# A change to a kernel

A Trainium2 kernel in raw Bass. Each change is traced through the code before it is run; then its result is given, and at the end why.

## The inputs

From the reference program:

~~~python
kernel_name = 'mk_decoder_postln_d1_seqx_r4_299f48'
~~~

The reference program's inputs, by name, type and shape:

~~~text
x: float32 [8, 512, 256]
ctx_1024: float32 [8, 64, 256]
L0_attn_ln_g: float32 [256]
L0_attn_ln_b: float32 [256]
L0_attn_W_in: float32 [1024, 256]
L0_attn_conv_w: float32 [512, 4]
L0_attn_conv_b: float32 [512]
L0_attn_W_x: float32 [48, 512]
L0_attn_W_dt: float32 [512, 16]
L0_attn_dt_bias: float32 [512]
L0_attn_A_log: float32 [512, 16]
L0_attn_D: float32 [512]
L0_attn_W_out: float32 [256, 512]
L0_xattn_Wq: float32 [256, 256]
L0_xattn_Wk: float32 [256, 256]
L0_xattn_Wv: float32 [256, 256]
L0_xattn_gru_wih: float32 [768, 256]
L0_xattn_gru_whh: float32 [768, 256]
L0_xattn_gru_bih: float32 [768]
L0_xattn_gru_bhh: float32 [768]
L0_xattn_slot_norm_w: float32 [256]
L0_xattn_input_norm_w: float32 [256]
L0_ffn_W_fc: float32 [1024, 256]
L0_ffn_W_proj: float32 [256, 1024]
~~~

## The kernel

This version passes the check below. Parts that the changes do not touch are left out, as marked.

~~~python
from contextlib import ExitStack
import numpy as np
import concourse.bass as bass
from concourse import mybir
F32 = mybir.dt.float32
BF16 = mybir.dt.bfloat16
ALU = mybir.AluOpType
ACT = mybir.ActivationFunctionType
AX = mybir.AxisListType
P = 128
BATCH, L, E = 8, 512, 256
DIN, NS, DTR, KC = 512, 16, 16, 4
M = 64
F = 4 * E
NI = 3
ET, DT, FT, TT = E // P, DIN // P, F // P, L // P
BC = 2 * NS
PAIRS = NS // 2
GROUPS = DT * PAIRS
LAG = 2
SCALE = float(E) ** -0.5
LN_EPS, RMS_EPS = 1e-5, 1e-6
BETA, THRESHOLD, STEPS = 0.9, 1.0, 5
HR = 4
DR = 3
HB = 3
Q = 32
def spike_points():
    one, beta = np.float32(THRESHOLD), np.float32(BETA)
    def spikes(y):
        mem, n = np.float32(0.0), 0
        for _ in range(STEPS):
            mem = beta * mem + y - one * np.float32(mem > one)
            n += int(mem > one)
        return n
# ... lines 36 to 43 left out
LN_EXP = "natural_log_exp_and_others"
COLS = {}
# ... lines 46 to 50 left out
NCOLS = _at
COUNTS = """
# ... lines 53 to 55 left out
op_full res_done post_stat post_aggr post_ve post_rs post_norm post_full hT_loaded
c_sq c_ve c_rs c_norm x_full pnT_ready g_ready vw_ready sq_ready lnss_done rsb_done mx_done sc_done ex_done
rz_done cs_eps rc_done an_done trz_ready r_ready z_ready zh_done v1_done n_ready nz_done h_done
xs_done x2_stat x2_aggr x2_ve x2_rs x2_norm x2T_ready
f_full unit_read f_sq fd_full spike x2_kept out_res out_stat out_aggr out_ve out_rs out_shift out_norm
xin_load xres_load ctx_load out_store
""".split()
def decoder_layer(nc, bc_dram, x, ctx_in, cols_d, w_inT, w_xT, w_dtT, w_outT, wq_d, wk_d, wv_d, wihT, whhT, w_fcT, w_prT, out):
    with ExitStack() as ctx:
        def sb(name, shape, dt=F32):
            return ctx.enter_context(nc.sbuf_tensor(name, shape, dt))
        def ps(name, shape):
            return ctx.enter_context(nc.psum_tensor(name, shape, F32))
# ... lines 69 to 72 left out
        whh = sb("whh", [P, ET, 3 * E])
        wvih = sb("wvih", [P, ET, 3 * E])
        mqk = sb("mqk", [P, ET, E])
        w_fc = sb("w_fc", [P, ET, F])
        w_pr = sb("w_pr", [P, FT, E])
        cols = sb("cols", [P, NCOLS])
        neg_a = sb("neg_a", [P, DT * NS])
        half_b = sb("half_b", [P, 6])
        half_d = sb("half_d", [P, DT])
        g_scale = sb("g_scale", [P, ET])
        ident = sb("ident", [P, P])
        ones = sb("ones", [P, M])
        mhalf = sb("mhalf", [P, TT])
        rms_eps = sb("rms_eps", [P, 1])
# ... lines 87 to 96 left out
        xin = sb("xin", [P, TT, E])
# ... lines 98 to 101 left out
        cb = sb("cb", [P, NS, L])
        bb = sb("bb", [P, HB, 2, L])
        x1 = sb("x1", [P, TT, E])
        hT = sb("hT", [P, ET, L])
        x2 = sb("x2", [P, TT, E])
        x2_old = sb("x2_old", [P, TT, E])
        x2T = sb("x2T", [P, ET, L])
        xs = sb("xs", [P, 4, 2 * L])
        tr, tz, zh, nn = (xs[:, j, :] for j in range(4))
        one_z = uth[:].rearrange("p c t -> p (c t)")
        y_sb = sb("y_sb", [P, 2 * L])[:]
        reg_m = sb("reg_m", [P, 4 * L])
# ... lines 114 to 116 left out
        cnt = sb("cnt", [P, 2 * L], BF16)[:]
        st = sb("st", [P, 2 * L])
        sc, rt = st[0:M, 0:L], st[0:M, L:2 * L]
        xn = st[:].rearrange("p (i e) -> p i e", e=E)
        ex = sb("ex", [2 * M, L])
        sums = sb("sums", [2 * M, 2])
        rc = sb("rc", [P, TT])
        gT = sb("gT", [P, ET, M])
        pnT = sb("pnT", [P, ET, M])
        vw = sb("vw", [2 * M, 3 * P])
        ctxt = sb("ctxt", [M, E])
        small = sb("small", [M, 8])
        stats = {n: (sb(f"{n}_st", [P, TT, 6]), sb(f"{n}_mv", [P, TT, 2]), sb(f"{n}_var", [P, TT]),
                     sb(f"{n}_rstd", [P, TT])) for n in ("next", "post", "x2", "out")}
        shift = {n: sb(f"{n}_sh", [P, TT]) for n in ("next", "out")}
        pb = ps("pb", [P, 4, L])
        py = ps("py", [P, L])
        pc = ps("pc", [P, L])
        px = ps("px", [P, 2, L])
        g_banks = (px[:, 0, :], px[:, 1, :], pb[:, 3, :])
        gate_bank = (g_banks[1], g_banks[2], g_banks[0], g_banks[1])
        cand_bank = (g_banks[2], g_banks[0])
        XR = 11
        dt_banks = (pb[:, 0, :], pc[:], py[:], pb[:, 3, :])
        u_banks = (px[:, 0, :], px[:, 1, :], pb[:, 3, :], px[:, 0, :])
        def x2T_bank(e, mamba):
            return (pb[:, 0, :], py[:])[e] if mamba else px[:, e, :]
        def op_bank(i2):
            return pb[:, 1 + i2 // 2, (i2 % 2) * E:(i2 % 2 + 1) * E]
        s = {n: ctx.enter_context(nc.semaphore(n)) for n in COUNTS}
        first_x_in = ctx.enter_context(nc.semaphore("first_x_in"))
        late_weights_in = ctx.enter_context(nc.semaphore("late_weights_in"))
        weights_in = ctx.enter_context(nc.semaphore("weights_in"))
        consts_done = ctx.enter_context(nc.semaphore("consts_done"))
        params_done = ctx.enter_context(nc.semaphore("params_done"))
        setup_full = ctx.enter_context(nc.semaphore("setup_full"))
        setup_copied = ctx.enter_context(nc.semaphore("setup_copied"))
        a_done = ctx.enter_context(nc.semaphore("a_done"))
        arrived = ctx.enter_context(nc.semaphore("arrived"))
        resumed = ctx.enter_context(nc.semaphore("resumed"))
        go = ctx.enter_context(nc.semaphore("go"))
        def col(name, j):
            return cols[:, COLS[name].start + j:COLS[name].start + j + 1]
        def tokens(dram, b):
            return dram[bass.ds(b, 1)].rearrange("a (i p) e -> (a p) i e", p=P)
        wq, wk, wv = (xs[:, 0:2, :].rearrange("p a (b t) -> p (a b) t", b=2)[:, j, :].rearrange("p (k n) -> p k n", k=ET) for j in range(3))
        wih = xs[:, 2:4, :].rearrange("p a t -> p (a t)")[:, 0:ET * 3 * E].rearrange("p (k n) -> p k n", k=ET)
        def pair(half, q):
            return bc_dram[half, 2 * q:2 * q + 2, :].rearrange("n t -> (n t)").partition_broadcast(P)
        def k_rows(w):
            return w.rearrange("(k p) n -> p k n", p=P)
# ... lines 168 to 170 left out
        MERGE_SLOT = 10
        CTX_AT = 4
        ROUNDS_AT = (0, 10, 20)
        GATES_AT = (3, 4, 7, 8)
        UNITS_AT = (9, 11, 12, 13, 14, 15, 16, 17, 19, 20, 22, 23, 24, 25, 27, 28)
        STORE_AT = 11
        block = ctx.enter_context(nc.Block())
        def meet(eng, nxt):
            eng.drain().then_inc(arrived, 1)
            eng.wait_ge(go, nxt)
            eng.sem_inc(resumed, 1)
        def iterations(eng, body):
            for i in range(3):
                body(i, True, i >= 1, i >= 2, False)
            with eng.Fori(3, BATCH) as i:
                body(i, True, True, True, True)
            for i in range(BATCH, BATCH + 3):
                body(i, False, i == BATCH, i <= BATCH + 1, True)
        SLOTS = GROUPS + LAG + 1
        SPIKE_AT = spike_points()
        SPIKE_OPS = STEPS + 1
        UPS = FT // 2
        def chunk_end(g):
            c, r = divmod(g - LAG, PAIRS)
            return c - 1 if 1 <= c <= DT and r == 0 else None
        plan = {}
        ENGINES = ("pe", "act", "dve", "pool")
        def place(position, *steps, on=ENGINES):
            for engine in on:
                plan.setdefault((engine, position), []).extend(steps)
# ... lines 201 to 209 left out
            for position, step in ((("mid", b + 2), ("score", k)), (("mid", b + 3), ("soft", k)), (b + 3, ("recol", k)), (("mid", b + 4), ("renorm", k)),
                                   (("mid", b + 7), ("hold", k))):
                place(position, step, on=("dve",))
            for position, step in ((b + 6, ("keep", k)), (b + 7, ("cand", k))):
                place(position, step, on=("pool",))
        place("start", ("ctx", 0), ("spike", 0), ("ctx_norm",))
        place("head", ("ctx", 1), ("ctx", 2), ("ctx", 3), on=("pe",))
        place("head", ("ctx", 1), on=("act",))
        for n in range(1, SPIKE_OPS):
            place("head", ("spike", n), on=("dve",))
        place(0, ("ctx", 2), ("ctx", 3), ("rest",), on=("act",))
        place(1, ("sp_exp",), on=("act",))
        place(2, ("sp_ln",), on=("act",))
        place(4, ("out_stats",))
# ... lines 224 to 227 left out
        for position, (half, name, j) in zip(UNITS_AT, units):
# ... lines 229 to 249 left out
        SPIKE_STEPS = ("spike", "out_stats", "out_shift", "out_norm")
        FFN_STEPS = ("up", "down", "keep_x2")
        MAMBA_STEPS = ("next_stats", "next_shift", "next_norm", "turn", "u", "conv", "uth", "ugate", "sp_exp", "sp_ln", "dt", "rest", "zed")
# ... lines 253 to 270 left out
        def _(sp_):
# ... lines 272 to 291 left out
            def body(i, mamba, slots, ffn, spikes):
                waits = []
                if mamba:
                    sp_.dma_start(xin[:], tokens(x, (i + 1) % BATCH)).then_inc(s["xin_load"], 16)
                    waits += ["xin_load", "ctx_load"]
                    for g in range(GROUPS):
                        q = g % PAIRS
                        if g >= HB:
                            sp_.wait_ge(s["mul_done"], g - HB + 1)
                        sp_.dma_start(bb[:, g % HB].rearrange("p n t -> p (n t)"), pair(0, q)).then_inc(s[f"b_in{g % HB}"], 16)
                        if g == CTX_AT:
                            if slots:
                                sp_.wait_ge(s["pnT_ready"], 2)
                            sp_.dma_start(ctxt[:], ctx_in[bass.ds(i, 1)].rearrange("a m e -> (a m) e")).then_inc(s["ctx_load"], 16)
                        if g == STORE_AT and spikes:
                            store_out(i)
                        if g < PAIRS:
                            sp_.dma_start(cb[:, 2 * q:2 * q + 2, :].rearrange("p n t -> p (n t)"), pair(1, q)).then_inc(s[f"cb_in{q}"], 16)
                if spikes:
                    if not mamba:
                        store_out(i)
                    waits += ["out_store"]
                if mamba:
                    if slots:
                        sp_.wait_ge(s["h_done"], NI)
                    else:
                        sp_.wait_ge(s["scan_done"], GROUPS)
                    sp_.dma_start(xres, tokens(x, i)).then_inc(s["xres_load"], 16)
                    waits += ["xres_load"]
                    keep_rows()
                for w in waits:
                    sp_.wait_ge(s[w], 16)
                sp_.wait_ge(arrived, 4)
                sp_.sem_clear(range(s[COUNTS[0]].num, s[COUNTS[-1]].num + 1))
                sp_.sem_clear(arrived)
                sp_.sem_inc(go, 1)
            iterations(sp_, body)
        @block.gpsimd
        def _(pool):
            pool.memset(ones[:], 1.0).then_inc(consts_done, 1)
            pool.memset(mhalf[:], -0.5).then_inc(consts_done, 1)
            pool.memset(rms_eps[:], RMS_EPS).then_inc(consts_done, 1)
            pool.memset(ident[:], 0.0).then_inc(consts_done, 1)
            pool.memset(d_a[:, :, :, 0:1], 0.0).then_inc(consts_done, 1)
            pool.wait_ge(consts_done, 5)
            pool.affine_select(out=ident[:], in_=ident[:], compare_op=ALU.not_equal, fill=1.0, base=0,
                               pattern=[[-1, P]], channel_multiplier=1).then_inc(consts_done, 1)
            def rstd(name):
                pool.wait_ge(s[f"{name}_ve"], 1)
                pool.tensor_tensor(stats[name][3][:], stats[name][2][:], mhalf[:], ALU.pow).then_inc(s[f"{name}_rs"], 1)
            rstd("next")
            meet(pool, 1)
            def slot_step(step, k=0, j=0, back=0, ffn=False, spikes=False, mamba=False, slots=False):
                if (step, k) == ("ctx", 0):
                    pool.wait_ge(s["c_ve"], 1)
                    pool.tensor_tensor(small[:, 2:3], small[:, 1:2], mhalf[0:M, 0:1], ALU.pow).then_inc(s["c_rs"], 1)
                elif step == "keep":
                    pool.wait_ge(s["z_ready"], 2 * k + 1)
                    pool.tensor_tensor(zh, tz, hT[:].rearrange("p a t -> p (a t)"), ALU.mult).then_inc(s["zh_done"], 1)
                elif step == "cand":
                    pool.wait_ge(s["n_ready"], ET * (k + 1))
                    pool.wait_ge(s["z_ready"], 2 * k + 2)
                    pool.tensor_tensor(nn, nn, one_z, ALU.mult).then_inc(s["nz_done"], 1)
                    pool.wait_ge(s["nz_done"], k + 1)
                    pool.wait_ge(s["zh_done"], k + 1)
                    pool.tensor_tensor(hT[:].rearrange("p a t -> p (a t)"), nn, zh, ALU.add).then_inc(s["h_done"], 1)
                elif (step, k) == ("final", 1):
                    rstd("x2")
                elif step == "out_stats":
                    rstd("out")
                elif step == "next_stats":
                    rstd("next")
                elif step == "dt":
                    step_size(k)
            def step_size(c):
                pool.wait_ge(s["sp_ln"], c + 1)
                pool.tensor_tensor(dt[:, c], dt[:, c], sp[:, c], ALU.add).then_inc(s["dt_ready"], 1)
            def body(i, mamba, slots, ffn, spikes):
                def filler(position):
                    take("pool", position, slot_step, mamba, slots, ffn, spikes)
                filler("start")
                if mamba:
                    step_size(0)
                for g in range(SLOTS):
                    if mamba and g < GROUPS:
                        q = g % PAIRS
                        pool.wait_ge(s["scan_done"], g + 1)
                        pool.wait_ge(s[f"cb_in{q}"], 16)
                        pool.tensor_tensor(h[:, g % HR], h[:, g % HR], cb[:, 2 * q:2 * q + 2], ALU.mult).then_inc(s["hc_done"], 1)
                    if mamba and chunk_end(g) is not None:
                        c = chunk_end(g)
                        pool.wait_ge(s["ypost_done"], c + 1)
                        pool.tensor_tensor(yv[:, c], yv[:, c], sz[:, c], ALU.mult).then_inc(s["yz_done"], 1)
                    filler(g)
                if mamba:
                    rstd("post")
                meet(pool, i + 2)
            iterations(pool, body)
        @block.tensor
        def _(pe):
            def merge_weights():
                pe.wait_ge(late_weights_in, 16 * len(late_loads))
                for e1 in range(ET):
                    for d in range(ET):
                        mm = pe.matmul(px[:, e1, 0:E], wk[:, d, e1 * P:(e1 + 1) * P], wq[:, d, :], start=(d == 0), stop=(d == ET - 1))
                mm.then_inc(setup_full, 1)
                for e1 in range(ET):
                    pe.wait_ge(setup_copied, e1 + 1)
                    for j in range(2):
                        for d in range(ET):
                            mm = pe.matmul(px[:, j, 0:384], wv[:, d, e1 * P:(e1 + 1) * P], wih[:, d, j * 384:(j + 1) * 384],
                                           start=(d == 0), stop=(d == ET - 1))
                    mm.then_inc(setup_full, 1)
# ... lines 405 to 418 left out
            def x_proj():
                pe.wait_ge(s["u_ready"], DT)
                for c in range(DT):
                    mm = pe.matmul(px[:, 1, :], w_x[:, c], u2[:, c], start=(c == 0), stop=(c == DT - 1))
                mm.then_inc(s["xproj_full"], 1)
# ... lines 424 to 426 left out
            for c in range(DT):
                u_proj(c)
            pe.wait_ge(params_done, 3)
            x_proj()
            meet(pe, 1)
            def slot_step(step, k=0, j=0, back=0, ffn=False, spikes=False, mamba=False, slots=False):
                if step == "ctx":
                    if k == 1:
                        pe.wait_ge(s["c_norm"], 1)
                        for e in range(ET):
                            mm = pe.transpose(px[:, 0, e * M:(e + 1) * M], ctxt[:, e * P:(e + 1) * P], ident[0:M, 0:M])
                        mm.then_inc(s["x_full"], 1)
                    if k == 2:
                        pe.wait_ge(s["pnT_ready"], 2)
                        for e in range(ET):
                            for d in range(ET):
# ... lines 443 to 545 left out
            def out_proj(c):
                for i2 in range(TT):
                    mm = pe.matmul(op_bank(i2), yv[:, c, i2 * P:(i2 + 1) * P], w_out[:, c], start=(c == 0 and i2 % 2 == 0), stop=(c == DT - 1),
                                   skip_group_check=True)
                    if c == DT - 1:
                        mm.then_inc(s["op_full"], 1)
# ... lines 552 to 596 left out
            def body(i, mamba, slots, ffn, spikes):
                def filler(position):
                    take("pe", position, slot_step, mamba, slots, ffn, spikes)
                if mamba:
                    dt_proj()
                filler("start")
                filler("head")
                for g in range(SLOTS):
                    if mamba:
                        if chunk_end(g) is not None:
                            y_back(chunk_end(g), reads_before_slot(g) if ffn else 0)
                        if LAG <= g < GROUPS + LAG:
                            hsum(g - LAG)
                        if g == MERGE_SLOT and not slots:
                            merge_weights()
                    filler(g)
                filler("end")
                if mamba:
                    pe.wait_ge(s["scan_done"], GROUPS)
                    pe.wait_ge(s["yz_done"], DT - 1)
                    for c in range(DT - 1):
                        out_proj(c)
                filler("late")
                if mamba:
                    pe.wait_ge(s["yz_done"], DT)
                    out_proj(DT - 1)
                    x_proj()
                    pe.wait_ge(s["post_norm"], TT)
                    if slots:
                        pe.wait_ge(s["x2T_ready"], ET)
                    for e in range(ET):
                        for i2 in range(TT):
                            mm = pe.transpose((pc, py)[e][:, i2 * P:(i2 + 1) * P], x1[:, i2, e * P:(e + 1) * P], ident[:])
                        mm.then_inc(s["post_full"], 1)
                meet(pe, i + 2)
            iterations(pe, body)
        @block.scalar
        def _(act):
            def merge_weights():
                act.wait_ge(setup_full, 1)
                act.activation(mqk[:], px[:, :, 0:E], ACT.Copy).then_inc(setup_copied, 1)
                for e1 in range(ET):
                    act.wait_ge(setup_full, 2 + e1)
                    act.activation(wvih[:, e1, :].rearrange("p (j n) -> p j n", n=384), px[:, :, 0:384], ACT.Copy).then_inc(setup_copied, 1)
            act.wait_ge(weights_in, 16 * len(loads))
            act.activation(neg_a[:], cols[:, COLS["A_log"]], ACT.Exp).then_inc(a_done, 1)
            def shifted(name, src, dst):
                act.wait_ge(s[f"{name}_shift"], 1)
                for i2 in range(TT):
                    act.activation(dst[:, i2], src[:, i2], ACT.Identity, scale=stats[name][3][:, i2:i2 + 1],
                                   bias=shift[name][:, i2:i2 + 1]).then_inc(s[f"{name}_norm"], 1)
            def next_copies():
                for e in range(ET):
# ... lines 650 to 660 left out
            def keep_bc():
                act.wait_ge(s["xproj_full"], 1)
                act.activation(xp, px[:, 1, :], ACT.Copy).then_inc(s["bc_kept"], 1)
# ... lines 664 to 674 left out
            meet(act, 1)
            def softplus_parts(c):
                act.wait_ge(s["pre_full"], 1 + c)
                act.activation(dt[:, c], dt_banks[c], ACT.Relu, bias=col("dt_bias", c))
                act.activation(sp[:, c], dt_banks[c], ACT.Abs, bias=col("dt_bias", c)).then_inc(s["sp_abs"], 1)
            def slot_step(step, k=0, j=0, back=0, ffn=False, spikes=False, mamba=False, slots=False):
                if step == "rest":
                    softplus_parts(2)
                    softplus_parts(3)
                    return
                if step == "ctx":
                    if k == 0:
                        act.activation(sc[:, 0:E], ctxt[:], ACT.Square, accum_out=small[:, 0:1]).then_inc(s["c_sq"], 1)
                    if k == 1:
                        act.wait_ge(s["x_full"], 1)
                        for e in range(ET):
                            act.activation(pnT[:, e], px[:, 0, e * M:(e + 1) * M], ACT.Copy, scale=col("input_w", e)).then_inc(s["pnT_ready"], 1)
                    if k == 2:
                        act.wait_ge(s["x_full"], 2)
                        for e in range(ET):
                            act.activation(gT[:, e], px[:, 1, e * M:(e + 1) * M], ACT.Copy, scale=g_scale[:, e:e + 1]).then_inc(s["g_ready"], 1)
                    if k == 3:
                        for j in range(2):
# ... lines 698 to 775 left out
            def body(i, mamba, slots, ffn, spikes):
                def filler(position):
                    take("act", position, slot_step, mamba, slots, ffn, spikes)
                filler("start")
                if mamba or slots:
                    act.preload_act_table_set(LN_EXP)
                if mamba:
                    softplus_parts(0)
                    act.wait_ge(s["sp_abs"], 1)
                    act.activation(sp[:, 0], sp[:, 0], ACT.Exp, scale=-1.0).then_inc(s["sp_exp"], 1)
                    act.wait_ge(s["sp_exp"], 1)
                    act.activation(sp[:, 0], sp[:, 0], ACT.Ln, bias=1.0).then_inc(s["sp_ln"], 1)
                    softplus_parts(1)
                filler("head")
                def decay(g):
                    c, n = g // PAIRS, 2 * (g % PAIRS)
                    if g % PAIRS == 0:
                        act.wait_ge(s["dt_ready"], c + 1)
                    if g >= DR:
                        act.wait_ge(s["scan_done"], g - DR + 1)
                    for j in range(2):
                        ins = act.activation(d_a[:, g % DR, j, 1:], dt[:, c, 1:], ACT.Exp, scale=neg_a[:, c * NS + n + j:c * NS + n + j + 1])
                    ins.then_inc(s["da_ready"], 1)
                for g in range(SLOTS):
                    if mamba:
                        if g == 0:
                            decay(0)
                            decay(1)
                        if g + 2 < GROUPS:
                            decay(g + 2)
                        if g > LAG and (g - LAG) % PAIRS == PAIRS - 1:
                            c = (g - LAG) // PAIRS
                            act.wait_ge(s["hsum_done"], PAIRS * (c + 1))
                            act.wait_ge(s["dt_ready"], DT)
                            act.activation(yv[:, c], py[:], ACT.Copy).then_inc(s["yt_ready"], 1)
                        if g == MERGE_SLOT and not slots:
                            merge_weights()
                    filler(g)
                filler("end")
                if mamba:
                    keep_bc()
                    for e in range(ET):
                        act.wait_ge(s["post_full"], e + 1)
                        act.activation(hT[:, e], (pc, py)[e][:], ACT.Copy).then_inc(s["hT_loaded"], 1)
                meet(act, i + 2)
            iterations(act, body)
        @block.vector
        def _(dve):
            def norm_stats(name, src):
                st, mv, var, _ = stats[name]
                for i2 in range(TT):
                    dve.bn_stats(st[:, i2], src[:, i2]).then_inc(s[f"{name}_stat"], 1)
                dve.wait_ge(s[f"{name}_stat"], TT)
                for i2 in range(TT):
                    dve.bn_aggr(mv[:, i2], st[:, i2]).then_inc(s[f"{name}_aggr"], 1)
                dve.wait_ge(s[f"{name}_aggr"], TT)
                dve.tensor_scalar(var[:], mv[:, :, 1], LN_EPS, None, ALU.add).then_inc(s[f"{name}_ve"], 1)
            def norm_apply(name, src, dst):
                _, mv, _, rstd = stats[name]
                dve.wait_ge(s[f"{name}_rs"], 1)
                for i2 in range(TT):
                    dve.tensor_scalar(dst[:, i2], src[:, i2], mv[:, i2, 0:1], rstd[:, i2:i2 + 1], ALU.subtract,
                                      ALU.mult).then_inc(s[f"{name}_norm"], 1)
            def norm_shift(name):
                dve.wait_ge(s[f"{name}_rs"], 1)
# ... lines 841 to 861 left out
            dve.tensor_tensor(half_b[:], cols[:, COLS["bih"]], cols[:, COLS["bhh"]], ALU.add).then_inc(params_done, 1)
# ... lines 863 to 921 left out
                    dve.tensor_scalar(rc[:], px[:, 0, 0:TT], RMS_EPS, None, ALU.add).then_inc(s["cs_eps"], 1)
# ... lines 923 to 926 left out
                    dve.scalar_tensor_tensor(ex[:], ex[:], sums[:, 1:2], px[:, 0, :], ALU.mult, ALU.mult).then_inc(s["an_done"], 1)
# ... lines 928 to 931 left out
                        dve.scalar_tensor_tensor(cand_bank[j2], cand_bank[j2], col("bhh", 4 + j2), tr[:, j2 * L:(j2 + 1) * L], ALU.add,
                                                 ALU.mult).then_inc(s["v1_done"], 1)
# ... lines 934 to 958 left out
            def body(i, mamba, slots, ffn, spikes):
                def filler(position):
                    take("dve", position, slot_step, mamba, slots, ffn, spikes)
                filler("start")
                filler("head")
                def step_input(c):
                    dve.wait_ge(s["dt_ready"], c + 1)
                    dve.tensor_tensor(pb[:, 0, :], dt[:, c], u2[:, c], ALU.mult).then_inc(s["dtu_ready"], 1)
                def mul(g):
                    c = g // PAIRS
                    dve.wait_ge(s[f"b_in{g % HB}"], 16 * (g // HB + 1))
                    if g % PAIRS == 0:
                        dve.wait_ge(s["dtu_ready"], c + 1)
                    if g:
                        dve.wait_ge(s["scan_done"], g)
                    dve.tensor_tensor(pb[:, 1:3, :], bb[:, g % HB], pb[:, 0:1, :].to_broadcast([P, 2, L]),
                                      ALU.mult).then_inc(s["mul_done"], 1)
                def scan(g):
                    dve.wait_ge(s["da_ready"], g + 1)
                    dve.wait_ge(s["mul_done"], g + 1)
                    if g >= HR:
                        dve.wait_ge(s["hsum_done"], g - HR + 1)
                    dve.tensor_tensor_scan(h2[:, g % HR], d_a2[:, g % DR], pb[:, 1:3, :].rearrange("p a t -> p (a t)"), 0.0,
                                           ALU.mult, ALU.add).then_inc(s["scan_done"], 1)
                for g in range(SLOTS):
                    if mamba:
                        if g == 0:
                            step_input(0)
                            mul(0)
                        if g < GROUPS:
                            scan(g)
                    filler(("mid", g))
                    if mamba:
                        if g < GROUPS - PAIRS and g % PAIRS == PAIRS - 1:
                            step_input(g // PAIRS + 1)
                        if g + 1 < GROUPS:
                            mul(g + 1)
                        if chunk_end(g) is not None:
                            c = chunk_end(g)
                            dve.wait_ge(s["yback_full"], c + 1)
                            dve.scalar_tensor_tensor(yv[:, c], u2[:, c], half_d[:, c:c + 1], pc[:], ALU.mult, ALU.add).then_inc(s["ypost_done"], 1)
                        if g == MERGE_SLOT and not slots:
                            dve.wait_ge(late_weights_in, 16 * len(late_loads))
                            dve.tensor_scalar(w_out[:], w_out[:], 0.5, None, ALU.mult)
                    filler(g)
                filler("end")
                if mamba:
                    dve.wait_ge(s["xres_load"], 16)
                    for i2 in range(TT):
                        dve.wait_ge(s["op_full"], 2 * (i2 // 2) + 2)
                        dve.scalar_tensor_tensor(xres[:, i2], xres[:, i2], 2.0, op_bank(i2), ALU.mult, ALU.add).then_inc(s["res_done"], 1)
                    dve.wait_ge(s["res_done"], TT)
                    norm_stats("post", xres)
                filler("post")
                if mamba:
                    norm_apply("post", xres, x1)
                meet(dve, i + 2)
            iterations(dve, body)
def kernel(**inputs):
    import numpy as np
    import concourse.bacc as bacc
    from concourse.bass_utils import run_bass_kernel_spmd
    def rows(a, n):
        a = np.asarray(a).reshape(n, P, -1)
        return a.transpose(1, 0, 2).reshape(P, -1)
# ... lines 1024 to 1042 left out
    args = [nc.dram_tensor(k, a.shape, F32, kind="ExternalInput").ap() for k, a in arrays.items()]
    out = nc.dram_tensor("x_out", (BATCH, L, E), F32, kind="ExternalOutput").ap()
    bc_dram = nc.dram_tensor("bc_rows", (2, NS, L), F32, kind="Internal").ap()
# ... lines 1046 to 1049 left out
~~~

## The check

Each version is built for the chip and then run in the instruction-level simulator with its race detector on. The run must end, and the outputs must be finite and agree with the reference within bounds. A version can fail by a data race, a semaphore race, a deadlock, NaN or inf, wrong values, a read of memory that it has not written, or a refusal by the build. The simulator fills memory that was never written with NaN and refuses most reads of bytes that still belong to an earlier tile.

## Change 1, to the kernel above

~~~diff
--- before.py
+++ after.py
@@ -59,6 +59,10 @@
 xs_done x2_stat x2_aggr x2_ve x2_rs x2_norm x2T_ready
 f_full unit_read f_sq fd_full spike x2_kept out_res out_stat out_aggr out_ve out_rs out_shift out_norm
 xin_load xres_load ctx_load out_store
+""".split()
+LAST = """
+e_up e_relu e_hid e_y e_spike e_res e_stat e_aggr e_var e_rstd e_shift e_norm e_store
+q_hT q_norm q_col q_spread q_gate q_cand_h q_cand_x q_sq q_h q_x2 q_x2T q_copied
 """.split()
 def decoder_layer(nc, bc_dram, x, ctx_in, cols_d, w_inT, w_xT, w_dtT, w_outT, wq_d, wk_d, wv_d, wihT, whhT, w_fcT, w_prT, out):
     with ExitStack() as ctx:
@@ -128,7 +132,7 @@
         small = sb("small", [M, 8])
         stats = {n: (sb(f"{n}_st", [P, TT, 6]), sb(f"{n}_mv", [P, TT, 2]), sb(f"{n}_var", [P, TT]),
                      sb(f"{n}_rstd", [P, TT])) for n in ("next", "post", "x2", "out")}
-        shift = {n: sb(f"{n}_sh", [P, TT]) for n in ("next", "out")}
+        shift = {n: sb(f"{n}_sh", [P, TT]) for n in ("next", "post", "out")}
         pb = ps("pb", [P, 4, L])
         py = ps("py", [P, L])
         pc = ps("pc", [P, L])
@@ -144,6 +148,7 @@
         def op_bank(i2):
             return pb[:, 1 + i2 // 2, (i2 % 2) * E:(i2 % 2 + 1) * E]
         s = {n: ctx.enter_context(nc.semaphore(n)) for n in COUNTS}
+        s.update({n: ctx.enter_context(nc.semaphore(n)) for n in LAST})
         first_x_in = ctx.enter_context(nc.semaphore("first_x_in"))
         late_weights_in = ctx.enter_context(nc.semaphore("late_weights_in"))
         weights_in = ctx.enter_context(nc.semaphore("weights_in"))
@@ -174,18 +179,28 @@
         GATES_AT = (3, 4, 7, 8)
         UNITS_AT = (9, 11, 12, 13, 14, 15, 16, 17, 19, 20, 22, 23, 24, 25, 27, 28)
         STORE_AT = 11
+        hid_last = cb[:, 0:FT, :]
+        y_last = (y_sb, pb[:, 0:2, :].rearrange("p a t -> p (a t)"), pb[:, 2:4, :].rearrange("p a t -> p (a t)"))
+        x2_last = (x2_old, x2, xin)
+        sum_last = (reg_m[:, 0:2 * L], bb[:, 0].rearrange("p n t -> p (n t)"), bb[:, 1].rearrange("p n t -> p (n t)"))
+        out_last = (reg_m[:, 2 * L:4 * L], bb[:, 2].rearrange("p n t -> p (n t)"), dt[:, 0:2, :].rearrange("p c t -> p (c t)"))
+        norm_last = ("out", "next", "post")
+        up_last = (pc, py)
+        cand_last = (pb[:, 2, :], g_banks[2])
+        HALF = TT // 2
+        def blocks(tile, i2):
+            return tile[:, i2 * E:(i2 + 1) * E]
         block = ctx.enter_context(nc.Block())
         def meet(eng, nxt):
             eng.drain().then_inc(arrived, 1)
             eng.wait_ge(go, nxt)
             eng.sem_inc(resumed, 1)
-        def iterations(eng, body):
+        def iterations(eng, body, drain):
             for i in range(3):
                 body(i, True, i >= 1, i >= 2, False)
             with eng.Fori(3, BATCH) as i:
                 body(i, True, True, True, True)
-            for i in range(BATCH, BATCH + 3):
-                body(i, False, i == BATCH, i <= BATCH + 1, True)
+            drain()
         SLOTS = GROUPS + LAG + 1
         SPIKE_AT = spike_points()
         SPIKE_OPS = STEPS + 1
@@ -213,8 +228,8 @@
             for position, step in ((b + 6, ("keep", k)), (b + 7, ("cand", k))):
                 place(position, step, on=("pool",))
         place("start", ("ctx", 0), ("spike", 0), ("ctx_norm",))
-        place("head", ("ctx", 1), ("ctx", 2), ("ctx", 3), on=("pe",))
-        place("head", ("ctx", 1), on=("act",))
+        place("head", ("load",), ("ctx", 1), ("ctx", 2), ("ctx", 3), on=("pe",))
+        place("head", ("load",), ("ctx", 1), on=("act",))
         for n in range(1, SPIKE_OPS):
             place("head", ("spike", n), on=("dve",))
         place(0, ("ctx", 2), ("ctx", 3), ("rest",), on=("act",))
@@ -325,7 +340,14 @@
                 sp_.sem_clear(range(s[COUNTS[0]].num, s[COUNTS[-1]].num + 1))
                 sp_.sem_clear(arrived)
                 sp_.sem_inc(go, 1)
-            iterations(sp_, body)
+            def drain():
+                for r, b in enumerate(range(BATCH - 3, BATCH)):
+                    for half in range(2):
+                        sp_.wait_ge(s["e_norm"], TT * r + HALF * (half + 1))
+                        sp_.dma_start(out[b].rearrange("(i p) e -> p i e", p=P)[:, half * HALF:(half + 1) * HALF],
+                                      out_last[r][:, half * L:(half + 1) * L].rearrange("p (i e) -> p i e", e=E)).then_inc(s["e_store"], 16)
+                sp_.wait_ge(s["e_store"], 16 * 6)
+            iterations(sp_, body, drain)
         @block.gpsimd
         def _(pool):
             pool.memset(ones[:], 1.0).then_inc(consts_done, 1)
@@ -386,7 +408,23 @@
                 if mamba:
                     rstd("post")
                 meet(pool, i + 2)
-            iterations(pool, body)
+            def drain():
+                def rstd_last(r, half):
+                    at = slice(half * HALF, (half + 1) * HALF)
+                    pool.wait_ge(s["e_var"], 2 * r + half + 1)
+                    pool.tensor_tensor(stats[norm_last[r]][3][:, at], stats[norm_last[r]][2][:, at], mhalf[:, at], ALU.pow).then_inc(s["e_rstd"], 1)
+                slot_step("ctx", 0)
+                for half in range(2):
+                    rstd_last(0, half)
+                slot_step("keep", 0)
+                slot_step("keep", 1)
+                for half in range(2):
+                    rstd_last(1, half)
+                slot_step("keep", 2)
+                rstd("x2")
+                for half in range(2):
+                    rstd_last(2, half)
+            iterations(pool, body, drain)
         @block.tensor
         def _(pe):
             def merge_weights():
@@ -430,9 +468,16 @@
             x_proj()
             meet(pe, 1)
             def slot_step(step, k=0, j=0, back=0, ffn=False, spikes=False, mamba=False, slots=False):
+                if step == "load":
+                    for e in range(ET):
+                        for i2 in range(TT):
+                            mm = pe.transpose(px[:, e, i2 * P:(i2 + 1) * P], x1[:, i2, e * P:(e + 1) * P], ident[:])
+                        mm.then_inc(s["post_full"], 1)
+                    return
                 if step == "ctx":
                     if k == 1:
                         pe.wait_ge(s["c_norm"], 1)
+                        pe.wait_ge(s["hT_loaded"], ET)
                         for e in range(ET):
                             mm = pe.transpose(px[:, 0, e * M:(e + 1) * M], ctxt[:, e * P:(e + 1) * P], ident[0:M, 0:M])
                         mm.then_inc(s["x_full"], 1)
@@ -621,15 +666,110 @@
                     pe.wait_ge(s["yz_done"], DT)
                     out_proj(DT - 1)
                     x_proj()
-                    pe.wait_ge(s["post_norm"], TT)
-                    if slots:
-                        pe.wait_ge(s["x2T_ready"], ET)
+                meet(pe, i + 2)
+            def drain():
+                def up(r, f):
+                    if f >= 2 or r:
+                        pe.wait_ge(s["e_relu"], FT * r + f - 1)
+                    if r and f == 0:
+                        pe.wait_ge(s["q_copied"], ET)
                     for e in range(ET):
-                        for i2 in range(TT):
-                            mm = pe.transpose((pc, py)[e][:, i2 * P:(i2 + 1) * P], x1[:, i2, e * P:(e + 1) * P], ident[:])
-                        mm.then_inc(s["post_full"], 1)
-                meet(pe, i + 2)
-            iterations(pe, body)
+                        mm = pe.matmul(up_last[f % 2][:], w_fc[:, e, f * P:(f + 1) * P], x2T[:, e], start=(e == 0), stop=(e == ET - 1))
+                    mm.then_inc(s["e_up"], 1)
+                def down(r, i2):
+                    if i2 == 0:
+                        pe.wait_ge(s["e_hid"], FT * (r + 1))
+                    for f in range(FT):
+                        mm = pe.matmul(blocks(y_last[r + 1], i2), hid_last[:, f, i2 * P:(i2 + 1) * P], w_pr[:, f],
+                                       start=(f == 0), stop=(f == FT - 1))
+                    mm.then_inc(s["e_y"], 1)
+                def norms(k):
+                    if k == 0:
+                        pe.wait_ge(s["vw_ready"], 2)
+                    for e in range(ET):
+                        pe.wait_ge(s["q_sq"], ET * k + e + 1)
+                        pe.matmul(px[0:M, 0, :], gT[:, e], hT[:, e], start=(e == 0), stop=(e == ET - 1))
+                        mm = pe.matmul(px[M:2 * M, 0, :], ones[:, 0:M], nn[:, e * L:(e + 1) * L], start=(e == 0), stop=(e == ET - 1))
+                    mm.then_inc(s["q_norm"], 1)
+                def gate_h(k, j):
+                    if j == 0 and k:
+                        pe.wait_ge(s["trz_ready"], 4 * k)
+                    if j == 1 and k:
+                        pe.wait_ge(s["n_ready"], ET * k)
+                    if j >= 2:
+                        pe.wait_ge(s["trz_ready"], 4 * k + j - 1)
+                    for e in range(ET):
+                        pe.matmul(gate_bank[j], whh[:, e, j * P:(j + 1) * P], hT[:, e], start=(e == 0), stop=False)
+                def gate_x(k, j):
+                    rows = slice((j % 2) * M, (j % 2 + 1) * M)
+                    pe.matmul(gate_bank[j], vw[rows, (j // 2) * P:(j // 2 + 1) * P], ex[rows], start=False, stop=True).then_inc(s["q_gate"], 1)
+                def cand_h(k, j):
+                    if j:
+                        pe.wait_ge(s["trz_ready"], 4 * k + 2)
+                    for e in range(ET):
+                        mm = pe.matmul(cand_last[j], whh[:, e, (4 + j) * P:(5 + j) * P], hT[:, e], start=(e == 0), stop=(e == ET - 1))
+                    mm.then_inc(s["q_cand_h"], 1)
+                def cand_x(k, j):
+                    pe.wait_ge(s["v1_done"], ET * k + j + 1)
+                    rows = slice(j * M, (j + 1) * M)
+                    pe.matmul(cand_last[j], vw[rows, 2 * P:3 * P], ex[rows], start=False, stop=True, skip_group_check=True).then_inc(s["q_cand_x"], 1)
+                def colsum(k):
+                    pe.wait_ge(s["ex_done"], 2 * k + 1)
+                    pe.wait_ge(s["rz_done"], k + 1)
+                    for b in range(TT):
+                        mm = pe.matmul(px[:, 0, b:b + 1], ex[0:M, b * P:(b + 1) * P], sums[0:M, 1:2], start=True, stop=True)
+                    mm.then_inc(s["q_col"], 1)
+                def spread(k):
+                    pe.wait_ge(s["rc_done"], k + 1)
+                    for b in range(TT):
+                        mm = pe.matmul(px[:, 0, b * P:(b + 1) * P], rc[:, b:b + 1].to_broadcast([P, P]), ident[:], start=True, stop=True)
+                    mm.then_inc(s["q_spread"], 1)
+                def third(k, fill):
+                    norms(k)
+                    gate_h(k, 0)
+                    gate_h(k, 1)
+                    if k:
+                        fill[0]()
+                    colsum(k)
+                    cand_h(k, 0)
+                    spread(k)
+                    fill[1]()
+                    pe.wait_ge(s["an_done"], k + 1)
+                    gate_x(k, 0)
+                    gate_x(k, 1)
+                    gate_h(k, 2)
+                    gate_x(k, 2)
+                    cand_h(k, 1)
+                    gate_h(k, 3)
+                    gate_x(k, 3)
+                    cand_x(k, 0)
+                    cand_x(k, 1)
+                    fill[2]()
+                slot_step("load")
+                up(0, 0)
+                slot_step("ctx", 1)
+                slot_step("ctx", 2)
+                up(0, 1)
+                slot_step("ctx", 3)
+                third(0, (lambda: None, lambda: None, lambda: (up(0, 2), up(0, 3))))
+                third(1, (lambda: (up(0, 4), up(0, 5)), lambda: None, lambda: (up(0, 6), up(0, 7))))
+                third(2, (lambda: down(0, 0), lambda: down(0, 1), lambda: (down(0, 2), down(0, 3))))
+                pe.wait_ge(s["q_h"], ET * NI)
+                for i2 in range(TT):
+                    for e in range(ET):
+                        o = (i2 % 2) * E + e * P
+                        mm = pe.transpose(px[:, i2 // 2, o:o + P], hT[:, e, i2 * P:(i2 + 1) * P], ident[:])
+                mm.then_inc(s["q_hT"], 1)
+                pe.wait_ge(s["x2_norm"], TT)
+                for e in range(ET):
+                    for i2 in range(TT):
+                        mm = pe.transpose(px[:, e, i2 * P:(i2 + 1) * P], x2_last[2][:, i2, e * P:(e + 1) * P], ident[:])
+                    mm.then_inc(s["q_x2T"], 1)
+                for f in range(FT):
+                    up(1, f)
+                for i2 in range(TT):
+                    down(1, i2)
+            iterations(pe, body, drain)
         @block.scalar
         def _(act):
             def merge_weights():
@@ -678,6 +818,11 @@
                 act.activation(dt[:, c], dt_banks[c], ACT.Relu, bias=col("dt_bias", c))
                 act.activation(sp[:, c], dt_banks[c], ACT.Abs, bias=col("dt_bias", c)).then_inc(s["sp_abs"], 1)
             def slot_step(step, k=0, j=0, back=0, ffn=False, spikes=False, mamba=False, slots=False):
+                if step == "load":
+                    for e in range(ET):
+                        act.wait_ge(s["post_full"], e + 1)
+                        act.activation(hT[:, e], px[:, e, :], ACT.Copy).then_inc(s["hT_loaded"], 1)
+                    return
                 if step == "rest":
                     softplus_parts(2)
                     softplus_parts(3)
@@ -814,11 +959,68 @@
                 filler("end")
                 if mamba:
                     keep_bc()
+                meet(act, i + 2)
+            def drain():
+                def norm_out(r, half):
+                    name = norm_last[r]
+                    act.wait_ge(s["e_shift"], 2 * r + half + 1)
+                    for i2 in range(half * HALF, (half + 1) * HALF):
+                        act.activation(blocks(out_last[r], i2), blocks(sum_last[r], i2), ACT.Identity, scale=stats[name][3][:, i2:i2 + 1],
+                                       bias=shift[name][:, i2:i2 + 1]).then_inc(s["e_norm"], 1)
+                def relu(r, *fs):
+                    for f in fs:
+                        if r and f == 0:
+                            act.wait_ge(s["e_y"], TT * r)
+                        act.wait_ge(s["e_up"], FT * r + f + 1)
+                        act.activation(hid_last[:, f], up_last[f % 2][:], ACT.Relu).then_inc(s["e_relu"], 1)
+                def squares(k):
                     for e in range(ET):
-                        act.wait_ge(s["post_full"], e + 1)
-                        act.activation(hT[:, e], (pc, py)[e][:], ACT.Copy).then_inc(s["hT_loaded"], 1)
-                meet(act, i + 2)
-            iterations(act, body)
+                        if k:
+                            act.wait_ge(s["q_h"], ET * (k - 1) + e + 1)
+                        act.activation(nn[:, e * L:(e + 1) * L], hT[:, e], ACT.Square).then_inc(s["q_sq"], 1)
+                def gate(k, j):
+                    act.wait_ge(s["q_gate"], 4 * k + j + 1)
+                    act.activation(xs[:, j // 2, (j % 2) * L:(j % 2 + 1) * L], gate_bank[j], ACT.Tanh, scale=0.5,
+                                   bias=half_b[:, j:j + 1]).then_inc(s["trz_ready"], 1)
+                act.preload_act_table_set(LN_EXP)
+                slot_step("load")
+                slot_step("ctx", 0)
+                squares(0)
+                slot_step("ctx", 1)
+                relu(0, 0)
+                slot_step("ctx", 2)
+                relu(0, 1)
+                slot_step("ctx", 3)
+                for k in range(NI):
+                    if k:
+                        act.preload_act_table_set(LN_EXP)
+                        squares(k)
+                    act.wait_ge(s["q_norm"], k + 1)
+                    act.activation(rt, px[M:2 * M, 0, :], ACT.Ln, scale=1.0 / E, bias=rms_eps[M:2 * M, :]).then_inc(s["lnss_done"], 1)
+                    act.wait_ge(s["lnss_done"], k + 1)
+                    act.activation(rt, rt, ACT.Exp, scale=-0.5).then_inc(s["rsb_done"], 1)
+                    slot_step("weigh", k)
+                    relu(0, *((), (4, 5), ())[k])
+                    gate(k, 0)
+                    gate(k, 1)
+                    slot_step("reset", k)
+                    gate(k, 2)
+                    gate(k, 3)
+                    slot_step("keep", k)
+                    for j in range(ET):
+                        act.wait_ge(s["q_cand_x"], ET * k + j + 1)
+                        act.activation(nn[:, j * L:(j + 1) * L], cand_last[j], ACT.Tanh, bias=col("bih", 4 + j)).then_inc(s["n_ready"], 1)
+                    relu(0, *((2, 3), (6, 7), ())[k])
+                    if k < 2:
+                        norm_out(0, k)
+                for e in range(ET):
+                    act.wait_ge(s["q_x2T"], e + 1)
+                    act.activation(x2T[:, e], px[:, e, :], ACT.Copy).then_inc(s["q_copied"], 1)
+                relu(1, *range(FT))
+                for r in (1, 2):
+                    for half in range(2):
+                        norm_out(r, half)
+            iterations(act, body, drain)
         @block.vector
         def _(dve):
             def norm_stats(name, src):
@@ -1013,7 +1215,106 @@
                 if mamba:
                     norm_apply("post", xres, x1)
                 meet(dve, i + 2)
-            iterations(dve, body)
+            def drain():
+                def spikes(r, half):
+                    at = slice(half * L, (half + 1) * L)
+                    n0 = SPIKE_OPS * (2 * r + half)
+                    if r:
+                        dve.wait_ge(s["e_y"], TT * (r - 1) + HALF * (half + 1))
+                    if n0:
+                        dve.wait_ge(s["e_spike"], n0)
+                    y, c = y_last[r][:, at], cnt[:, at]
+                    dve.tensor_scalar(c, y, SPIKE_AT[0], None, ALU.is_gt).then_inc(s["e_spike"], 1)
+                    for n in range(1, STEPS):
+                        dve.wait_ge(s["e_spike"], n0 + n)
+                        dve.scalar_tensor_tensor(c, y, SPIKE_AT[n], c, ALU.is_gt, ALU.add).then_inc(s["e_spike"], 1)
+                    dve.wait_ge(s["e_spike"], n0 + STEPS)
+                    dve.scalar_tensor_tensor(sum_last[r][:, at], c, 1.0 / STEPS, x2_last[r][:].rearrange("p i e -> p (i e)")[:, at], ALU.mult,
+                                             ALU.add).then_inc(s["e_spike"], 1)
+                def stats_out(r, half):
+                    st, mv, var, _ = stats[norm_last[r]]
+                    dve.wait_ge(s["e_spike"], SPIKE_OPS * (2 * r + half + 1))
+                    for i2 in range(half * HALF, (half + 1) * HALF):
+                        dve.bn_stats(st[:, i2], blocks(sum_last[r], i2)).then_inc(s["e_stat"], 1)
+                    dve.wait_ge(s["e_stat"], TT * r + HALF * (half + 1))
+                    for i2 in range(half * HALF, (half + 1) * HALF):
+                        dve.bn_aggr(mv[:, i2], st[:, i2]).then_inc(s["e_aggr"], 1)
+                    dve.wait_ge(s["e_aggr"], TT * r + HALF * (half + 1))
+                    dve.tensor_scalar(var[:, half * HALF:(half + 1) * HALF], mv[:, half * HALF:(half + 1) * HALF, 1], LN_EPS, None,
+                                      ALU.add).then_inc(s["e_var"], 1)
+                def shift_out(r, half):
+                    at = slice(half * HALF, (half + 1) * HALF)
+                    dve.wait_ge(s["e_rstd"], 2 * r + half + 1)
+                    dve.scalar_tensor_tensor(shift[norm_last[r]][:, at], stats[norm_last[r]][1][:, at, 0], -1.0, stats[norm_last[r]][3][:, at],
+                                             ALU.mult, ALU.mult).then_inc(s["e_shift"], 1)
+                def hidden(r, f):
+                    dve.wait_ge(s["e_relu"], FT * r + f + 1)
+                    dve.tensor_tensor(hid_last[:, f], hid_last[:, f], hid_last[:, f], ALU.mult).then_inc(s["e_hid"], 1)
+                def recol(k):
+                    dve.wait_ge(s["q_col"], k + 1)
+                    dve.tensor_scalar(rc[:], px[:, 0, 0:TT], RMS_EPS, None, ALU.add).then_inc(s["cs_eps"], 1)
+                    dve.wait_ge(s["cs_eps"], k + 1)
+                    dve.reciprocal(rc[:], rc[:]).then_inc(s["rc_done"], 1)
+                def renorm(k):
+                    dve.wait_ge(s["q_spread"], k + 1)
+                    dve.scalar_tensor_tensor(ex[:], ex[:], sums[:, 1:2], px[:, 0, :], ALU.mult, ALU.mult).then_inc(s["an_done"], 1)
+                def hold(k, j):
+                    dve.wait_ge(s["r_ready"], k + 1)
+                    dve.wait_ge(s["q_cand_h"], ET * k + j + 1)
+                    dve.scalar_tensor_tensor(cand_last[j], cand_last[j], col("bhh", 4 + j), tr[:, j * L:(j + 1) * L], ALU.add,
+                                             ALU.mult).then_inc(s["v1_done"], 1)
+                def update(k, j):
+                    at = slice(j * L, (j + 1) * L)
+                    dve.wait_ge(s["z_ready"], 2 * k + 2)
+                    dve.wait_ge(s["n_ready"], ET * k + j + 1)
+                    dve.tensor_tensor(nn[:, at], nn[:, at], one_z[:, at], ALU.mult).then_inc(s["nz_done"], 1)
+                    dve.wait_ge(s["zh_done"], k + 1)
+                    dve.wait_ge(s["nz_done"], ET * k + j + 1)
+                    dve.tensor_tensor(hT[:, j], nn[:, at], zh[:, at], ALU.add).then_inc(s["q_h"], 1)
+                def third(k, fill):
+                    slot_step("score", k)
+                    fill[0]()
+                    slot_step("soft", k)
+                    recol(k)
+                    fill[1]()
+                    renorm(k)
+                    fill[2]()
+                    hold(k, 0)
+                    hold(k, 1)
+                    fill[3]()
+                    update(k, 0)
+                    update(k, 1)
+                slot_step("ctx", 0)
+                slot_step("ctx_norm")
+                hidden(0, 0)
+                spikes(0, 0)
+                stats_out(0, 0)
+                shift_out(0, 0)
+                hidden(0, 1)
+                third(0, (lambda: None, lambda: None, lambda: spikes(0, 1), lambda: (stats_out(0, 1), shift_out(0, 1))))
+                third(1, (lambda: (hidden(0, 2), hidden(0, 3)), lambda: None, lambda: (hidden(0, 4), hidden(0, 5)), lambda: None))
+                third(2, (lambda: (hidden(0, 6), hidden(0, 7)), lambda: None, lambda: None, lambda: None))
+                x2v = x2_last[2][:].rearrange("p i e -> p (i e)")
+                dve.wait_ge(s["q_hT"], 1)
+                dve.tensor_tensor(x2v, px[:].rearrange("p a t -> p (a t)"), x1[:].rearrange("p i e -> p (i e)"), ALU.add).then_inc(s["xs_done"], 1)
+                dve.wait_ge(s["xs_done"], 1)
+                norm_stats("x2", x2_last[2])
+                norm_apply("x2", x2_last[2], x2_last[2])
+                spikes(1, 0)
+                for f in range(4):
+                    hidden(1, f)
+                spikes(1, 1)
+                for f in range(4, FT):
+                    hidden(1, f)
+                for half in range(2):
+                    stats_out(1, half)
+                for half in range(2):
+                    shift_out(1, half)
+                for half in range(2):
+                    spikes(2, half)
+                    stats_out(2, half)
+                    shift_out(2, half)
+            iterations(dve, body, drain)
 def kernel(**inputs):
     import numpy as np
     import concourse.bacc as bacc
~~~

### Trace

1. Hunks in order.
   - A `LAST` list of semaphores is added beside `COUNTS`; a "post" shift tile is added (`[P, TT]`, 16 bytes per partition).
   - Aliases are added: `hid_last` = cb, `y_last` = y_sb, pb banks 0-1, pb banks 2-3, `x2_last` = x2_old, x2, xin, `sum_last` and `out_last` in reg_m, bb and dt, `up_last` = pc, py, `cand_last` = pb bank 2, pb bank 3.
   - `iterations` takes `drain` in place of three more bodies.
   - A ("load",) step opens "head" for PE and ACT. It transposes x1 into px and copies px into hT, replacing the end-of-body transposes into pc/py.
   - Each of the five engines gets a `drain`.

2. The moved load inside the loop. x1 is written by DVE `norm_apply("post", xres, x1)` before `meet`, and PE transposes it in the next body after `go`. The last px users of the previous body are `x_proj` (px bank 1) and `keep_bc`, both before the drain in `meet`. In "head", PE ctx 1 overwrites px bank 0 only after `pe.wait_ge(s["hT_loaded"], ET)`, so both ACT copies are done. `post_full` and `hT_loaded` stay in `COUNTS` and are cleared each round. How `take` gates the new step for i = 0 is in left-out code.

3. What the drain inherits. After body 7, the slots have produced x2 for batch 6, the FFN has produced y_sb and x2_old for batch 5, and x1 holds batch 7. `x2_last = (x2_old, x2, xin)` with `range(BATCH - 3, BATCH)` stores batches 5, 6, 7. ctxt for batch 7 was loaded at g = 4 of body 7 and its load awaited before `go`. These agree. The `COUNTS` semaphores start at 0; those in `LAST` are untouched by the loop.

4. PSUM in `third(0)`.
   - `norms` uses px bank 0 and waits `vw_ready` 2; `gate_h(0,0)` uses px bank 1, `gate_h(0,1)` pb bank 3.
   - `colsum` reuses px bank 0 after `ex_done` and `rz_done`; `spread` after `rc_done`; `gate_h(0,2)` after `an_done`.
   - `cand_h(0,1)` takes pb bank 3 after `trz_ready` 2, when ACT has read gate 1; `gate_h(0,3)` takes px bank 1 after the same count.
   - For k = 1, `norms` waits `q_sq` 3, which ACT raises after its gate 2 read. `gate_h(1,1)` waits `n_ready` 2 before pb bank 3.
   
   `down(0, i2)` writes pb banks 0-1, which no gate uses. No bank conflict appears here.

5. FFN counts. `up(0,2)` waits `e_relu` 1 and `up(0,3)` waits 2, so each pc/py bank has been read. `relu(0,2,3)` follows the ACT k = 0 round; `relu(0,4,5)` and `relu(0,6,7)` lie in k = 1. `down(0,0)` in `third(2)` waits `e_hid` 8: DVE runs `hidden` 0,1 before `third(0)`, 2,3 and 4,5 in `third(1)`, and 6,7 in fill 0 of `third(2)`. That totals 8, with no cycle.

6. ACT at the head of its drain: `slot_step("load")` writes hT with `hT_loaded`, then ctx 0, then `squares(0)` reads hT. `if k: act.wait_ge(s["q_h"], ...)` puts no wait at k = 0. Does anything order the read? ACT's next wait on another engine is `x_full`, after the squares. The kernel elsewhere waits for its own results (`sp_abs`, `lnss_done`). The Trainium skill, on VectorE, warns that same-engine read-after-write needs a semaphore or an intervening op. Here at least two activations lie between each write and its read. This is an unguarded dependence, possibly reported as a race, but the printed facts do not make that certain.

7. Pool's drain, in issue order with its waits:
   - ctx 0: `c_ve` 1.
   - `rstd_last(0,0)`: `e_var` 1. `rstd_last(0,1)`: `e_var` 2.
   - `slot_step("keep", 0)`: `z_ready` 1. `slot_step("keep", 1)`: `z_ready` 3.
   - `rstd_last(1,0)`: `e_var` 2·1+0+1 = 3. `rstd_last(1,1)`: `e_var` 4.
   - `slot_step("keep", 2)`: `z_ready` 5, raising `zh_done` to 3.
   - `rstd("x2")`, then `rstd_last(2, half)`.

8. Who raises `e_var`? Only DVE `stats_out`, once per call. DVE calls `stats_out(0,0)` before `third(0)` (value 1) and `stats_out(0,1)` in fill 3 of `third(0)` (value 2). The fills of `third(1)` contain only `hidden`, those of `third(2)` only `hidden(0,6)`, `hidden(0,7)`. The third call, `stats_out(1,0)`, stands after `norm_apply("x2", ...)`, hence after all of `third(2)`.

9. Can `third(2)` finish without Pool's third keep? It ends with `update(2,0)` and `update(2,1)`, each of which has `dve.wait_ge(s["zh_done"], k + 1)`, that is 3. `zh_done` is raised only by Pool's keep step, once per call. Pool has then made 2 and is held at `rstd_last(1,0)` for `e_var` 3. So DVE waits for `zh_done` 3 from Pool, while Pool waits for `e_var` 3 from a DVE instruction behind that wait. Each engine has one instruction stream with its own program counter, as the Trainium skill's architecture page states, so neither can skip its wait.

10. Could another increment break the cycle? The sync engine's drain clears no semaphore; it only waits on `e_norm` and `e_store` and stores. PE and ACT have no increment on `e_var` or `zh_done`. The x2 norm is a second tie: it waits `x2_rs`, raised by the Pool instruction that also stands behind `rstd_last(1, ...)`. The earlier pair does not have this trouble: `stats_out(0,1)` precedes `update(0,0)`, so Pool passes both `rstd_last(0, half)` calls before `keep` 0 is needed.

11. The rest. PE stops at `q_h` 6, ACT at `q_x2T`, and the sync engine has seen `e_norm` reach 4 for batch 5, then waits for 6. Everything after `third(2)` is never reached.

12. Weighing. The cycle between Pool's `rstd_last(1,0)` and DVE's `update(2,0)` holds on every schedule and every input. The `squares(0)` read of hT is a possible earlier race on ACT, but not certain. The forecast is a hang in the drain, in the third round of batch 7.

Verdict before the run: it deadlocks (chance of passing: 2 in 100).

### Result

The version failed with a data race.

~~~text
RaceCondition: Single-core race (core 0)
READ(hT) without proper synchronization with prior op WRITE(hT) which is Activation instruction #1333, but this READ is only synchronized with Activation instructions through #1332.
Prior Instruction I-4737 : ACT Activation wait:S[post_full]>=1 out=[dt.float32@hT_set:[[1024, 128], [1, 512]]] in=[dt.float32@px_set:[[1024, 128], [1, 512]], 0, 1, 0] func=ActivationFunctionType.Copy  update:S[hT_loaded]++1
Current Instruction I-4741 : ACT Activation out=[dt.float32@xs_set+3072:[[4096, 128], [1, 512]]] in=[dt.float32@hT_set:[[1024, 128], [1, 512]], 0, 1, 0] func=ActivationFunctionType.Square  update:S[q_sq]++1
~~~

## Trying a fix

Step 6 found the reported race: I-4741, the k = 0 `Square`, reads `hT` without waiting for `hT_loaded` from I-4737 (#1333; synchronized only through #1332). Steps 7 to 9 found the hidden cycle: Pool's third keep and `rstd("x2")` must precede the `e_var` 3 wait.

~~~diff
--- before.py
+++ after.py
@@ -419,8 +419,8 @@
                 slot_step("keep", 0)
                 slot_step("keep", 1)
+                slot_step("keep", 2)
+                rstd("x2")
                 for half in range(2):
                     rstd_last(1, half)
-                slot_step("keep", 2)
-                rstd("x2")
                 for half in range(2):
                     rstd_last(2, half)
@@ -978,4 +978,6 @@
                         if k:
                             act.wait_ge(s["q_h"], ET * (k - 1) + e + 1)
+                        else:
+                            act.wait_ge(s["hT_loaded"], e + 1)
                         act.activation(nn[:, e * L:(e + 1) * L], hT[:, e], ACT.Square).then_inc(s["q_sq"], 1)
                 def gate(k, j):
~~~

Each first-round square now waits for its own half of `hT`; the increments precede the wait, so it cannot stall. Pool can raise `zh_done` 3 and `x2_rs` before it needs `e_var` 3, and the `e_rstd` counts keep their order. No space is added. The main risk is another missing dependence later in the drain, especially in left-out score, soft or keep steps. The printed chains appear complete, so a pass is likely. Chance of passing: 80 in 100.

The patched version passed the check.

The run confirms that the two hunks together pass; the patched version was not run on a chip. The added `hT_loaded` wait cures the reported race and leaves the moved load in place. The Pool reorder was not run alone; by the code it removes the cycle. It adds no order that DVE does not already impose, since `stats_out(1, 0)` already stands behind the third keep and the x2 norm on DVE. The forecast's guess about left-out score, soft and keep steps met no fault.

## Why change 1 failed

The deciding rule is that this race detector does not take program order on ACT as synchronization; the message shows it. The Bass rules add that same-engine waits are often required. Before the change, the copies into `hT` stood at the end of the body, and the drain in `meet` lay between them and the next body.

The second fault, read from the code and not shown by a run of its own, follows the rule that an in-order engine must not wait for a count whose increment stands behind something that it issues only later.

Whether a chip would read stale data is unclear. The second load copy and the ctx Square lie between writer and reader for e = 0. The Trainium skill's VectorE page says one intervening op removed the stale read, but measured that for DVE ops. For ScalarE it reports only an accumulator result used as the next op's scale.

The trace in hindsight. Step 6 found the place and quoted the `if k:` wait, then said that the printed facts "do not make that certain". It weighed the intervening activations by a measurement of stale reads between DVE ops. The check runs a race detector, and the printed code already waits for its own results on the same engine: `act.wait_ge(s["sp_abs"], 1)` before the Exp and `act.wait_ge(s["lnss_done"], k + 1)`. The semaphore to wait on existed, and nothing made ACT wait on it before the Square, so the report was to be expected.

Step 12 therefore ranked wrongly: `squares(0)` is met at the start of the drain, well before the third round.

The cycle of steps 7 to 10 recounts correctly. That hang was never seen in a run, since the race came first and the patched version no longer has it: `keep` 2 and `rstd("x2")` now precede every `rstd_last` of r = 1 and 2.

To carry over. When a write is moved next to a reader on the same engine's queue, look for something before the first trip's read that covers the write, such as a wait on the writer's own semaphore, a wait on a count that another engine raises after it has waited for the write, or an explicit drain of that engine. Look above all where the loop's wait is skipped at k = 0. As the message shows for ACT, intervening instructions do not satisfy this race detector.
